# Dense latent attention, six local-attention layers, and a final layer norm

A Trainium2 kernel in raw Bass, and a series of changes to it. Each change is traced through the code, then its result is given.

`dense_attention` loops over four batches and computes 16-head attention with a maximum-subtracted softmax, using bf16 splits of queries and keys. `local_layers` runs 24 turns (six layers times four batches), with a first and a last turn peeled off a `Fori` loop; each turn has eight score steps over 32-wide windows and then a feed-forward block. The Tensor engine does projections, scores, transposes and output products into PSUM tensors, the Scalar engine evacuates and exponentiates, the Vector engine takes maxima and norms, and GpSimd shifts inputs, scales the rotary tables and takes `pow`. Counting semaphores order the engines: the PSUM tensors of the two attention parts are handed over and back through counts, and most same-engine dependences wait on their own increments. `final_layernorm` transposes, normalises and stores the result.

## The inputs

The reference program's inputs, by name, type and shape:

~~~text
L0_attn_x: float32 [4, 512, 128]
L0_attn_Wd_q_w: float32 [128, 64]
L0_attn_Wd_q_b: float32 [64]
L0_attn_Wu_q_w: float32 [64, 128]
L0_attn_Wu_q_b: float32 [128]
L0_attn_Wq_r_w: float32 [64, 128]
L0_attn_Wq_r_b: float32 [128]
L0_attn_Wk_r_w: float32 [128, 128]
L0_attn_Wk_r_b: float32 [128]
L0_attn_Wd_kv_w: float32 [128, 64]
L0_attn_Wd_kv_b: float32 [64]
L0_attn_Wu_k_w: float32 [64, 128]
L0_attn_Wu_k_b: float32 [128]
L0_attn_Wu_v_w: float32 [64, 128]
L0_attn_Wu_v_b: float32 [128]
L0_attn_Wo_w: float32 [128, 128]
L0_attn_Wo_b: float32 [128]
L0_ffn_Wqkv: float32 [6, 128, 3072]
L0_ffn_q_scale: float32 [6, 64]
L0_ffn_k_scale: float32 [6, 64]
L0_ffn_Wo: float32 [6, 1024, 128]
L0_ffn_ln_g: float32 [6, 128]
L0_ffn_ln_b: float32 [6, 128]
L0_ffn_W1: float32 [6, 128, 682]
L0_ffn_b1: float32 [6, 682]
L0_ffn_W2: float32 [6, 341, 128]
L0_ffn_b2: float32 [6, 128]
~~~

## The kernel

This version passes the check below. Parts that the changes do not touch are left out, as marked.

~~~python
from contextlib import ExitStack
import numpy as np
import concourse.bass as bass
from concourse import mybir
F32 = mybir.dt.float32
BF16 = mybir.dt.bfloat16
ACT = mybir.ActivationFunctionType
ALU = mybir.AluOpType
AX = mybir.AxisListType
B, S, D = 4, 512, 128
NT = S // 128
H = 16
HD = D // H
LAT = 64
SCORE_SCALE = 1.0 / float(np.sqrt(np.float32(H + LAT + LAT)))
DEPTH = 6
DH = 64
HP = H // 2
W = 32
QK_SCALE = 8.0
FI = int(D * 4 * 2 / 3)
FC = [min(128, FI - c) for c in range(0, FI, 128)]
EPS = 1e-5
NIT = DEPTH * B
TERMS = 9
ROWS = TERMS * HD
def dense_attention(nc, a, keep):
    q_parts = nc.dram_tensor("q_parts", [3, 128, S], BF16, kind="Internal").ap()
    k_parts = nc.dram_tensor("k_parts", [3, 128, S], BF16, kind="Internal").ap()
    m_parts = nc.dram_tensor("m_parts", [3, H * NT, 128], BF16, kind="Internal").ap()
    with ExitStack() as c:
        def sb(name, shape, dt=F32):
            return c.enter_context(nc.sbuf_tensor(name, shape, dt))
        def sem(name):
            return c.enter_context(nc.semaphore(name))
# ... lines 36 to 51 left out
        V = sb("V", [128, NT, H, 32])
# ... lines 53 to 55 left out
        P = sb("P", [128, 2, 4, NT, S])
# ... lines 57 to 60 left out
        y = sb("y", [128, NT, 128])
        stats = sb("stats_a", [128, NT, 6])
        mv = sb("mv_a", [128, NT, 2])
        rstd = sb("rstd_a", [128, NT])
        ps_d = [c.enter_context(nc.psum_tensor(f"ps_d{i}", [128, S], F32)) for i in range(2)]
        ps_a = [c.enter_context(nc.psum_tensor(f"ps_a{i}", [128, 2, S], F32)) for i in range(2)]
        ps_pv = c.enter_context(nc.psum_tensor("ps_pv", [128, S], F32))
        ps_m = c.enter_context(nc.psum_tensor("ps_m", [128, S], F32))
# ... lines 69 to 73 left out
        pv_full, pv_free = sem("ps_pv_full"), sem("ps_pv_free")
        m_full, m_free = sem("ps_m_full"), sem("ps_m_free")
        s_dve = sem("a_dve_chain")
        s_part = sem("a_parts_split")
        s_scr = sem("a_parts_in_dram")
        s_stack = sem("a_stacked")
        s_nmp = sem("a_negmax_split")
        s_nscr = sem("a_negmax_in_dram")
        s_nrow = [sem(f"a_negmax_rows{g}") for g in range(H // 4)]
        s_stats, s_aggr, s_mv = sem("a_stats_done"), sem("a_aggr_begun"), sem("a_mv_done")
        s_var = sem("a_var_done")
        s_rstd = sem("a_rstd_done")
        s_y = sem("a_y_normalised")
        ND = 7 + H * NT + 1
        NA = 2 + 2 * H + 2
        NM = 8
        G = H // 4
        block = c.enter_context(nc.Block())
        steps = [(0, None, None), (1, None, None), (2, 0, None), (3, 1, 0), (None, 2, 1), (None, 3, 2), (None, None, 3)]
# ... lines 93 to 119 left out
        @block.gpsimd
        def _(pool):
            nc.gpsimd.memset(V[:], 0.0).then_inc(s_const, 1)
            nc.gpsimd.memset(K9[:], 1.0).then_inc(s_const, 1)
            nc.gpsimd.memset(keep.half[:], -0.5).then_inc(s_const, 1)
            pool.wait_ge(s_const, 3)
            nc.gpsimd.memset(V[:, :, :, HD:HD + 1], 1.0).then_inc(s_const, 1)
            with pool.Fori(0, B) as b:
                pool.wait_ge(s_var, b + 1)
                nc.gpsimd.tensor_tensor(rstd[:], mv[:, :, 1], keep.half[:, 0:NT], ALU.pow).then_inc(s_rstd, 1)
        @block.tensor
        def _(pe):
            pe.wait_ge(s_w, 16 * 7)
            pe.wait_ge(s_const, 4)
            with pe.Fori(0, B) as b:
                nd, na, nm = [0], [0], [0]
                def bank_d():
                    k = nd[0]
                    nd[0] += 1
                    pe.wait_ge(d_free, ND * b + k + 1)
                    return ps_d[k % 2]
                def bank_a():
                    k = na[0]
                    na[0] += 1
                    pe.wait_ge(a_free, NA * b + k + 1)
                    return ps_a[k % 2]
                def bank_m():
                    k = nm[0]
                    nm[0] += 1
                    pe.wait_ge(m_free, NM * b + k + 1)
                    return ps_m
# ... lines 151 to 156 left out
                pe.wait_ge(a_free, NA * b + 3)
                nc.tensor.matmul(ps[:, 0, :], wA[:, 0, :], xT[:], start=True, stop=True).then_inc(a_full, 1)
                pe.wait_ge(a_free, NA * b + 4)
                ql, kl = slice(0, LAT), slice(LAT, 2 * LAT)
                for lhsT, rhs in ((wU[ql, 1, :], lat[ql, :]), (wU[ql, 2, :], lat[ql, :]), (wU[ql, 0, :], lat[ql, :]),
                                  (wA[:, 1, :], xT[:]), (wA[:, 2, :], xT[:]), (wU[kl, 0, :], lat[kl, :])):
                    nc.tensor.matmul(bank_d()[:], lhsT, rhs, start=True, stop=True).then_inc(d_full, 1)
                ps = bank_d()
                for t in range(NT):
# ... lines 166 to 169 left out
                def max_scores(h):
                    for t in range(NT):
                        nc.tensor.matmul(bank_d()[:], Q9[0:ROWS, h, 128 * t:128 * t + 128], K9[0:ROWS, h, :],
                                         start=True, stop=True).then_inc(d_full, 1)
                def exp_scores(h):
                    for u in range(2):
                        ps = bank_a()
                        for t in range(2):
                            k0 = 128 * (2 * u + t)
                            last = nc.tensor.matmul(ps[:, t, :], K9[:, h, k0:k0 + 128], Q9[:, h, :], start=True, stop=True)
                        last.then_inc(a_full, 1)
# ... lines 181 to 230 left out
                def full():
                    k = na[0]
                    na[0] += 1
                    act.wait_ge(a_full, NA * b + k + 1)
                    return ps_a[k % 2]
# ... lines 236 to 250 left out
                nc.scalar.copy(oT[:], ps[:, 0, :]).then_inc(a_free, 1)
                ps = full()
                nc.scalar.copy(keep.xF[:, bass.ds(b * S, S)], ps[:, 0, :]).then_inc(a_free, 1)
        @block.vector
        def _(dve):
            dve.sem_inc(d_free, 2)
            dve.sem_inc(m_free, 1)
            dve.wait_ge(s_w, 16 * 7)
            dve.wait_ge(s_const, 4)
            CH = 2 * 4 + G * 3 + 1 + 1
            with dve.Fori(0, B) as b:
                nd, nm, ch = [0], [0], [0]
                def full():
                    k = nd[0]
                    nd[0] += 1
                    dve.wait_ge(d_full, ND * b + k + 1)
                    return ps_d[k % 2]
                def full_m():
                    k = nm[0]
                    nm[0] += 1
                    dve.wait_ge(m_full, NM * b + k + 1)
                    return ps_m
                def then(ins):
                    ch[0] += 1
                    ins.then_inc(s_dve, 1)
                    dve.wait_ge(s_dve, CH * b + ch[0])
                for k in range(2):
                    bias = 1 + 3 * k
                    nc.vector.scalar_tensor_tensor(t_cos[:], full()[:], bcol[:, bias + 1:bias + 2], rope[:, 0, :], ALU.add, ALU.mult).then_inc(d_free, 1)
                    nc.vector.scalar_tensor_tensor(t_sin[:], full()[:], bcol[:, bias + 2:bias + 3], rope[:, 1, :], ALU.add, ALU.mult).then_inc(d_free, 1)
                    dve.wait_ge(d_free, ND * b + 2 + 3 * k + 2)
                    then(nc.vector.tensor_tensor(t_cos[:], t_cos[:], t_sin[:], ALU.add))
                    nc.vector.scalar_tensor_tensor(q_f[:], full()[:], bcol[:, bias:bias + 1], t_cos[:], ALU.add, ALU.add).then_inc(d_free, 1)
                    dve.wait_ge(d_free, ND * b + 2 + 3 * k + 3)
                    then(nc.vector.tensor_copy(part[:, k, 0, :], q_f[:]))
                    then(nc.vector.tensor_tensor(rest[:], q_f[:], part[:, k, 0, :], ALU.subtract))
                    then(nc.vector.tensor_copy(part[:, k, 1, :], rest[:]))
                    nc.vector.tensor_tensor(part[:, k, 2, :], rest[:], part[:, k, 1, :], ALU.subtract).then_inc(s_part, 1)
                ps = full()
# ... lines 290 to 292 left out
                for gm, ge, gv in steps:
                    if gm is not None:
                        for h in range(4 * gm, 4 * gm + 4):
                            for t in range(NT):
                                nc.vector.tensor_reduce(negmax[:, h, t:t + 1], full()[:], AX.X, ALU.max, negate=True).then_inc(d_free, 1)
                        ps = full_m()
                        if gm:
                            dve.wait_ge(s_nscr, 64 * b + 16 * gm)
                        then(nc.vector.tensor_copy(nm_part[:, 0, :], ps[0:4 * NT, 0:128]))
                        nc.vector.tensor_tensor(nm_rest[:], ps[0:4 * NT, 0:128], nm_part[:, 0, :], ALU.subtract).then_inc(m_free, 1)
                        dve.wait_ge(m_free, NM * b + nm[0] + 1)
                        then(nc.vector.tensor_copy(nm_part[:, 1, :], nm_rest[:]))
                        nc.vector.tensor_tensor(nm_part[:, 2, :], nm_rest[:], nm_part[:, 1, :], ALU.subtract).then_inc(s_nmp, 1)
                    if gv is not None:
                        ps = full_m()[:].rearrange("p (t h d) -> p t h d", t=NT, h=4)
                        then(nc.vector.reciprocal(rden[:], ps[:, :, :, HD]))
                        nc.vector.tensor_tensor(o_t[:, :, 4 * gv:4 * gv + 4, :], ps[:, :, :, 0:HD],
                                                rden[:].rearrange("p t (h o) -> p t h o", o=1).broadcast_to([128, NT, 4, HD]),
                                                ALU.mult).then_inc(m_free, 1)
                ps = full()
                nc.vector.tensor_tensor(y[:], ps[:].rearrange("p (t n) -> p t n", t=NT), x_b[:], ALU.add).then_inc(d_free, 1)
                dve.wait_ge(d_free, ND * (b + 1) + 2)
                then(nc.vector.tensor_tensor(y[:], y[:], brow[:, 1:2, :].broadcast_to([128, NT, 128]), ALU.add))
                for t in range(NT):
                    nc.vector.bn_stats(stats[:, t, :], y[:, t, :]).then_inc(s_stats, 1)
                dve.wait_ge(s_stats, NT * (b + 1))
                dve.sem_inc(s_aggr, 1)
                for t in range(NT):
                    nc.vector.bn_aggr(mv[:, t, :], stats[:, t, :]).then_inc(s_mv, 1)
                dve.wait_ge(s_mv, NT * (b + 1))
                nc.vector.tensor_scalar(mv[:, :, 1], mv[:, :, 1], EPS, None, ALU.add).then_inc(s_var, 1)
                dve.wait_ge(s_rstd, b + 1)
                for t in range(NT):
                    nc.vector.tensor_scalar(y[:, t, :], y[:, t, :], mv[:, t, 0:1], rstd[:, t:t + 1],
                                            ALU.subtract, ALU.mult).then_inc(s_y, 1)
                dve.wait_ge(s_y, NT * (b + 1))
                then(nc.vector.tensor_copy(keep.x1[:, bass.ds(b * NT, NT), :], y[:]))
                assert ch[0] == CH, ch
class Uses:
    def __init__(self, per_turn):
        self.per_turn, self.n, self.in_loop = per_turn, 0, 0
    def enter_loop(self, turn):
        self.in_loop, self.entered = turn * self.per_turn, self.n
    def leave_loop(self, turns):
        assert self.n == self.entered + self.per_turn
        self.n, self.in_loop = self.entered + turns * self.per_turn, 0
    def next(self):
        n = self.n
        self.n += 1
        return self.in_loop + n, n
def local_layers(nc, a, keep):
    with ExitStack() as c:
        def sb(name, shape, dt=F32):
            return c.enter_context(nc.sbuf_tensor(name, shape, dt))
        def sem(name):
            return c.enter_context(nc.semaphore(name))
# ... lines 349 to 370 left out
        V = sb("Vw", [128, S // W, HP, DH + 1])
        P = sb("Pl", [128, 2, 8, 2 * W])
        ss_max = sb("ss_max", [128, 8])
        PT = sb("PT", [128, 2, 4, 128])
# ... lines 375 to 377 left out
        xs2 = sb("xs2", [128, S])
        stats = sb("stats", [128, NT, 6])
        mv = sb("mv", [128, NT, 2])
        rstd = sb("rstd", [128, NT])
        xn = sb("xn", [128, NT, D])
# ... lines 383 to 385 left out
        ps_p = [c.enter_context(nc.psum_tensor(f"ps_p{i}", [128, S], F32)) for i in range(2)]
        ps_t = [c.enter_context(nc.psum_tensor(f"ps_t{i}", [128, S], F32)) for i in range(2)]
        ps_s = c.enter_context(nc.psum_tensor("ps_s", [128, 8, 2 * W], F32))
        ps_o = c.enter_context(nc.psum_tensor("ps_o", [128, 2, S], F32))
        ps_f = c.enter_context(nc.psum_tensor("ps_f", [128, S], F32))
        s_c = sem("b_const_loaded")
        s_init = sem("b_init")
        s_initv = sem("b_init_vector")
        ld = {n: sem("ld_" + n) for n in ("wqk", "scales", "wv", "wo", "cols", "w1", "w2")}
        ready = {n: sem("ready_" + n) for n in ld}
        tab_made = sem("tab_made")
        p_full, p_free = sem("ps_p_full"), sem("ps_p_free")
        t_full, t_free = sem("ps_t_full"), sem("ps_t_free")
        f_full, f_free = sem("ps_f_full"), sem("ps_f_free")
        s_full, max_done, sub_done, exp_done = sem("scores_done"), sem("max_done"), sem("sub_done"), sem("exp_done")
        pv_done, rden_done, o_done = sem("pv_done"), sem("rden_done"), sem("o_done")
        xs_done = sem("xs_done")
        sq_done, ss_done, rm_done, rn_done = sem("sq_done"), sem("ss_done"), sem("rm_done"), sem("rn_done")
        nq_done, cos_done, sin_done, rope_done = sem("nq_done"), sem("cos_done"), sem("sin_done"), sem("rope_done")
        xs2_done = sem("xs2_done")
        values_begun, aggr_begun = sem("values_begun"), sem("aggr_begun")
        st_done, mv_done, var_done, rstd_done = sem("stats_done"), sem("mv_done"), sem("var_done"), sem("rstd_done")
        PROJ, TR, FF = 8 * NT, 16 + 8 + 8 + 1 + 3, 6
        block = c.enter_context(nc.Block())
        def turns(engine, body, counters):
            body(0, True, False)
            with engine.Fori(1, NIT - 1) as it:
                for u in counters:
                    u.enter_loop(it - 1)
                body(it, False, False)
            for u in counters:
                u.leave_loop(NIT - 2)
            body(NIT - 1, False, True)
        def ahead(it, t):
            return it + t // NT, t % NT
        @block.sync
        def _(sp):
            sp.dma_start(tab[:], a["tab"]).then_inc(s_c, 16)
            sp.dma_start(mask_f[:], a["mask"]).then_inc(s_c, 16)
            def src(n, layer):
                if n == "scales":
                    return a[n][bass.ds(layer, 1)].rearrange("o k d -> o (k d)").broadcast_to([128, 4 * DH])
                names = "o p " + " ".join("xyz"[:len(a[n].shape) - 2])
                return a[n][bass.ds(layer, 1)].rearrange(names + " -> p (o " + names[4:] + ")")
            def flat(x):
                return x[:] if len(x.shape) == 2 else x[:].rearrange("p a b -> p (a b)")
            dst = {"wqk": wqk, "scales": scales, "wv": wv, "wo": wo, "cols": cols, "w1": w1, "w2": w2}
            used = {"wqk": (p_full, PROJ * B, -4), "scales": (tab_made, NT * B, 0), "wv": (p_full, PROJ * B, 0),
                    "wo": (f_full, FF * B, 1 - FF), "cols": (f_free, FF * B, 1), "w1": (f_full, FF * B, 0), "w2": (f_full, FF * B, 0)}
            def load(layer, first):
                for group in (("wqk", "scales", "wv"), ("wo",), ("cols", "w1", "w2")):
                    for n in group:
                        if not first:
# ... lines 439 to 441 left out
                    for n in group:
                        sp.wait_ge(ld[n], 16 * (layer + 1))
                        sp.sem_inc(ready[n], B)
            load(0, True)
            with sp.Fori(1, DEPTH) as layer:
                load(layer, False)
        @block.gpsimd
        def _(pool):
            nc.gpsimd.memset(xs[:], 0.0).then_inc(s_init, 1)
            nc.gpsimd.memset(kT[:], 0.0).then_inc(s_init, 1)
            nc.gpsimd.memset(V[:], 1.0).then_inc(s_init, 1)
            pool.wait_ge(s_init, 3)
            pool.wait_ge(s_c, 32)
            x = keep.xF
            def shift(it, t):
                it2, t2 = ahead(it, t)
                base = (it2 % B) * S + 128 * t2
                tiles = NT * it + t
                if not (isinstance(tiles, int) and tiles < NT):
                    pool.wait_ge(p_full, 8 * (tiles - 3))
                nc.gpsimd.tensor_copy(xs[0:64, W + 128 * t2:W + 128 * t2 + 128], x[0:64, bass.ds(base, 128)]).then_inc(xs_done, 1)
                pool.wait_ge(xs_done, 2 * tiles + 1)
                skip = 1 if t2 == 0 else 0
                nc.gpsimd.tensor_copy(xs[64:128, W + 128 * t2 + skip:W + 128 * t2 + 128],
                                      x[64:128, bass.ds(base - 1 + skip, 128 - skip)]).then_inc(xs_done, 1)
                pool.wait_ge(xs_done, 2 * tiles + 2)
            def tables(it, t):
                it2, t2 = ahead(it, t)
                tiles = NT * it + t
                if t2 == 0:
                    pool.wait_ge(ready["scales"], it2 + 1)
                if not (isinstance(tiles, int) and tiles == 0):
                    pool.wait_ge(cos_done, tiles)
                    pool.wait_ge(sin_done, 2 * tiles)
                nc.gpsimd.tensor_tensor(st[:], tab[:, t2, :], scales[:], ALU.mult).then_inc(tab_made, 1)
            def norm_and_sin(it, t):
                tiles = NT * it + t
                pool.wait_ge(rm_done, tiles + 1)
                nc.gpsimd.tensor_tensor(rn[:], ss[:], keep.half[:, 0:2 * H], ALU.pow).then_inc(rn_done, 1)
                pool.wait_ge(nq_done, tiles + 1)
                pool.wait_ge(tab_made, tiles + 1)
                if not (isinstance(tiles, int) and tiles == 0):
                    pool.wait_ge(rope_done, tiles)
                n4 = nq[:].rearrange("p (k h) (e d) -> p k h e d", k=2, e=2)
                r4 = rsin[:].rearrange("p (k h) (e d) -> p k h e d", k=2, e=2)
                sin = st[:, 2 * DH:4 * DH].rearrange("p (k o e d) -> p k o e d", k=2, o=1, e=2)
                for e in range(2):
                    nc.gpsimd.tensor_tensor(r4[:, :, :, e, :], n4[:, :, :, 1 - e, :],
                                            sin[:, :, :, e, :].broadcast_to([128, 2, H, DH // 2]), ALU.mult).then_inc(sin_done, 1)
            def shift2(it):
                pool.wait_ge(f_free, FF * it + 2)
                base = (it % B) * S
                nc.gpsimd.tensor_copy(xs2[0:64, :], x[0:64, bass.ds(base, S)]).then_inc(xs2_done, 1)
                pool.wait_ge(xs2_done, 2 * it + 1)
                nc.gpsimd.tensor_copy(xs2[64:128, 1:S], x[64:128, bass.ds(base, S - 1)]).then_inc(xs2_done, 1)
                pool.wait_ge(xs2_done, 2 * it + 2)
            def rstd_of(it):
                pool.wait_ge(var_done, it + 1)
                nc.gpsimd.tensor_tensor(rstd[:], mv[:, :, 1], keep.half[:, 0:NT], ALU.pow).then_inc(rstd_done, 1)
            nc.gpsimd.memset(xs2[:], 0.0).then_inc(s_init, 1)
            pool.wait_ge(s_init, 4)
            for t in range(2):
                shift(0, t)
                tables(0, t)
                norm_and_sin(0, t)
            shift(0, 2)
            def body(it, first, last):
                for s in range(8):
                    t, hh = s // 2, s % 2
                    if s == 3 and not first:
                        shift2(it - 1)
                        rstd_of(it - 1)
                    if hh == 0 and not (last and t + 2 >= NT):
                        tables(it, t + 2)
                        norm_and_sin(it, t + 2)
                    if hh == 1 and not (last and t + 3 >= NT):
                        shift(it, t + 3)
            turns(pool, body, [])
            shift2(NIT - 1)
            rstd_of(NIT - 1)
        @block.tensor
        def _(pe):
            up, ut, uf = Uses(PROJ), Uses(TR), Uses(FF)
# ... lines 525 to 527 left out
            def bank_p():
                n, bank = up.next()
                pe.wait_ge(p_free, n + 1)
                return ps_p[bank % 2]
            copied = {}
            def bank_t(what=None):
                n, bank = ut.next()
                pe.wait_ge(t_free, n + 1)
                copied[what] = n + 3
                return ps_t[bank % 2]
            def bank_f():
                n, _ = uf.next()
                pe.wait_ge(f_free, n + 1)
                return ps_f
            def project_qk(it, t):
                it2, t2 = ahead(it, t)
                if t2 == 0:
                    pe.wait_ge(ready["wqk"], it2 + 1)
                pe.wait_ge(xs_done, 2 * (NT * it + t + 1))
                for j in range(4):
                    nc.tensor.matmul(bank_p()[:], xs[:, W + 128 * t2:W + 128 * t2 + 128], wqk[:, S * j:S * j + S],
                                     start=True, stop=True).then_inc(p_full, 1)
            def project_v(it, t, windows):
                it2, t2 = ahead(it, t)
                if t2 == 0:
                    pe.wait_ge(ready["wv"], it2 + 1)
                for w in windows:
                    ps = bank_p()
                    for e in range(2):
                        last = nc.tensor.matmul(ps[64 * e:64 * e + 64, :], xs[:, 128 * t2 + W * w:128 * t2 + W * w + 2 * W],
                                                wv[:, e, :], start=True, stop=True, skip_group_check=True)
                    last.then_inc(p_full, 1)
            def transpose_qk(it, t):
                pe.wait_ge(rope_done, NT * it + t + 1)
                flat = rot[:].rearrange("p h d -> p (h d)")
                for j in range(4):
                    ps = bank_t()
                    for i in range(4):
                        last = nc.tensor.transpose(ps[:, 128 * i:128 * i + 128], flat[:, S * j + 128 * i:S * j + 128 * i + 128], ident[:])
                    last.then_inc(t_full, 1)
            def scores(it, s):
                t, hh = s // 2, s % 2
                n = 8 * it + s
                if not (isinstance(n, int) and n == 0):
                    pe.wait_ge(sub_done, n)
                nc.tensor.matmul(ps_s[:], ident_b[:], mask[:, 0 if t == 0 else 1, :, :], start=True, stop=False, skip_group_check=True)
                rows = slice(64 * hh, 64 * hh + 64)
                for j in range(8):
                    for w in range(4):
                        q0 = 128 * t + W * w
                        last = nc.tensor.matmul(ps_s[W * w:W * w + W, j, :], qT[rows, j, q0:q0 + W],
                                                kT[rows, j, q0:q0 + 2 * W], start=False, stop=True, skip_group_check=True)
                last.then_inc(s_full, 1)
            def transpose_p(n, bank):
                pe.wait_ge(exp_done, n + 1)
                ps = bank_t("PT")
                for j in range(4):
                    last = nc.tensor.transpose(ps[:, 128 * j:128 * j + 128], P[:, bank, 2 * j:2 * j + 2, :].rearrange("p e k -> p (e k)"), ident[:])
                last.then_inc(t_full, 1)
            def values(it, s):
                t, hh = s // 2, s % 2
                n = 8 * it + s
                pe.wait_ge(t_free, copied["PT"])
                pe.wait_ge(p_free, 2 + 8 * (NT * it + t + 1))
                if not (isinstance(n, int) and n == 0):
                    pe.wait_ge(o_done, n)
                pe.sem_inc(values_begun, 1)
                for j in range(4):
                    for e in range(2):
                        for w in range(4):
                            rows = slice(64 * e, 64 * e + 64)
                            last = nc.tensor.matmul(ps_o[W * w:W * w + W, e, (DH + 1) * j:(DH + 1) * (j + 1)],
                                                    PT[rows, s % 2, j, W * w:W * w + W], V[rows, 4 * t + w, 4 * hh + j, :],
                                                    start=True, stop=True, skip_group_check=True)
                last.then_inc(pv_done, 1)
            def transpose_o(n, bank):
                pe.wait_ge(o_done, n + 1)
                ps = bank_t("oT")
                for j in range(4):
                    last = nc.tensor.transpose(ps[:, 128 * j:128 * j + 128], o[:, bank, j, :, :].rearrange("p e d -> p (e d)"), ident[:])
                last.then_inc(t_full, 1)
            def output_projection(it):
                ps = bank_f()
                pe.wait_ge(ready["wo"], it + 1)
                pe.wait_ge(t_free, copied["oT"])
                for j in range(HP):
                    last = nc.tensor.matmul(ps[:], wo[:, j, :], oT[:, j, :], start=j == 0, stop=j == HP - 1)
                last.then_inc(f_full, 1)
            def ffn_in(it):
                ps = bank_f()
                pe.wait_ge(xs2_done, 2 * (it + 1))
                for t in range(NT):
                    last = nc.tensor.transpose(ps[:, 128 * t:128 * t + 128], xs2[:, 128 * t:128 * t + 128], ident[:])
                last.then_inc(f_full, 1)
            def ffn_norm(it):
                ps = bank_t("xnT")
                pe.wait_ge(f_free, FF * it + 3)
                for t in range(NT):
                    last = nc.tensor.transpose(ps[:, 128 * t:128 * t + 128], xn[:, t, :], ident[:])
                last.then_inc(t_full, 1)
            def ffn_gates(it):
                pe.wait_ge(t_free, copied["xnT"])
                pe.wait_ge(ready["w1"], it + 1)
                for k, m in enumerate(FC):
                    c0 = FI + 128 * k
                    nc.tensor.matmul(bank_t(f"gate{k}")[0:m, :], w1[:, c0:c0 + m], xnT[:], start=True, stop=True).then_inc(t_full, 1)
            def ffn_values(it, k):
                c0, m = 128 * k, FC[k]
                pe.wait_ge(t_free, copied[f"gate{k}"])
                nc.tensor.matmul(bank_f()[0:m, :], w1[:, c0:c0 + m], xnT[:], start=True, stop=True).then_inc(f_full, 1)
            def ffn_out(it):
                ps = bank_f()
                pe.wait_ge(ready["w2"], it + 1)
                for k, m in enumerate(FC):
                    last = nc.tensor.matmul(ps[:], w2[0:m, k, :], hid[0:m, k, :], start=k == 0, stop=k == len(FC) - 1)
                last.then_inc(f_full, 1)
# ... lines 644 to 701 left out
            def full_p():
                n, bank = up.next()
                act.wait_ge(p_full, n + 1)
                return ps_p[bank % 2]
            def full_t():
                n, bank = ut.next()
                act.wait_ge(t_full, n + 1)
                return ps_t[bank % 2]
            def take_qk(it, t):
                tiles = NT * it + t
                if not (isinstance(tiles, int) and tiles == 0):
                    act.wait_ge(nq_done, tiles)
                for j in range(4):
                    nc.scalar.copy(qk[:, 8 * j:8 * j + 8, :], full_p()[:].rearrange("p (h d) -> p h d", d=DH)).then_inc(p_free, 1)
                act.wait_ge(p_free, 2 + 8 * tiles + 4)
                nc.scalar.activation(sq[:], qk[:], ACT.Square).then_inc(sq_done, 1)
            def take_v(it, t, windows):
                _, t2 = ahead(it, t)
                for w in windows:
                    nc.scalar.copy(V[:, 4 * t2 + w, :, 0:DH], full_p()[:].rearrange("p (h d) -> p h d", d=DH)).then_inc(p_free, 1)
            def take_qkT(it, t):
                _, t2 = ahead(it, t)
                for j in range(4):
                    src = full_t()[:].rearrange("p (j q) -> p j q", j=4)
                    dst, c0 = (qT, 0) if j < 2 else (kT, W)
                    nc.scalar.copy(dst[:, 4 * (j % 2):4 * (j % 2) + 4, c0 + 128 * t2:c0 + 128 * t2 + 128], src).then_inc(t_free, 1)
            def exps(n, bank):
                act.wait_ge(sub_done, n + 1)
                nc.scalar.activation(P[:, bank], P[:, bank], ACT.Exp, scale=QK_SCALE).then_inc(exp_done, 1)
            def take_PT(n, bank):
                ps = full_t()
                if not (isinstance(n, int) and n < 2):
                    act.wait_ge(pv_done, n - 1)
                nc.scalar.copy(PT[:, bank], ps[:].rearrange("p (j q) -> p j q", j=4)).then_inc(t_free, 1)
            def take_oT(s):
                t, hh = s // 2, s % 2
                nc.scalar.copy(oT[:, 4 * hh:4 * hh + 4, 128 * t:128 * t + 128],
                               full_t()[:].rearrange("p (j q) -> p j q", j=4)).then_inc(t_free, 1)
            def take_xnT(it):
                ps = full_t()
                act.wait_ge(ready["cols"], it + 1)
                nc.scalar.activation(xnT[:], ps[:], ACT.Identity, bias=cols[:, 1:2], scale=cols[:, 0:1]).then_inc(t_free, 1)
            def gates(it):
                for k, m in enumerate(FC):
                    nc.scalar.activation(gate[0:m, k, :], full_t()[0:m, :], ACT.Gelu, bias=cols[0:m, 6 + k:7 + k]).then_inc(t_free, 1)
# ... lines 747 to 781 left out
        def _(dve):
# ... lines 783 to 789 left out
            def full_f():
                n, _ = uf.next()
                dve.wait_ge(f_full, n + 1)
                return ps_f
            def maxima(it, s):
                n = 8 * it + s
                dve.wait_ge(s_full, n + 1)
                nc.vector.tensor_reduce(ss_max[:], ps_s[:], AX.X, ALU.max).then_inc(max_done, 1)
                dve.wait_ge(max_done, n + 1)
                nc.vector.tensor_tensor(P[:, s % 2], ps_s[:], ss_max[:].rearrange("p (h o) -> p h o", o=1).broadcast_to([128, 8, 2 * W]),
                                        ALU.subtract).then_inc(sub_done, 1)
            def normalise_qk(it, t):
                tiles = NT * it + t
                dve.wait_ge(sq_done, tiles + 1)
                if not (isinstance(tiles, int) and tiles == 0):
                    dve.wait_ge(nq_done, tiles)
                nc.vector.tensor_reduce(ss[:], sq[:], AX.X, ALU.add).then_inc(ss_done, 1)
                dve.wait_ge(ss_done, tiles + 1)
                nc.vector.tensor_scalar(ss[:], ss[:], 1e-24, None, ALU.max).then_inc(rm_done, 1)
# ... lines 809 to 822 left out
            def add_sin(it, t):
                tiles = NT * it + t
                dve.wait_ge(sin_done, 2 * (tiles + 1))
                dve.wait_ge(cos_done, tiles + 1)
                nc.vector.tensor_tensor(rot[:], rot[:], rsin[:], ALU.add).then_inc(rope_done, 1)
            def divide(n, bank):
                dve.wait_ge(pv_done, n + 1)
                v = ps_o[:, :, 0:4 * (DH + 1)].rearrange("p e (j d) -> p e j d", j=4)
                nc.vector.reciprocal(rden[:], v[:, :, :, DH]).then_inc(rden_done, 1)
                dve.wait_ge(rden_done, n + 1)
                nc.vector.tensor_tensor(o[:, bank].rearrange("p j e d -> p e j d"), v[:, :, :, 0:DH],
                                        rden[:].rearrange("p e (j o) -> p e j o", o=1).broadcast_to([128, 2, 4, DH]),
                                        ALU.mult).then_inc(o_done, 1)
            def residual(it):
                ps = full_f()
                cur = x[:, bass.ds((it % B) * S, S)]
                nc.vector.tensor_tensor(cur, ps[:], cur, ALU.add).then_inc(f_free, 1)
            def norm(it):
                ps = full_f()
                for t in range(NT):
                    nc.vector.bn_stats(stats[:, t, :], ps[:, 128 * t:128 * t + 128]).then_inc(st_done, 1)
                dve.wait_ge(st_done, NT * (it + 1))
                dve.sem_inc(aggr_begun, 1)
                for t in range(NT):
                    nc.vector.bn_aggr(mv[:, t, :], stats[:, t, :]).then_inc(mv_done, 1)
                dve.wait_ge(mv_done, NT * (it + 1))
                nc.vector.tensor_scalar(mv[:, :, 1], mv[:, :, 1], EPS, None, ALU.add).then_inc(var_done, 1)
                dve.wait_ge(rstd_done, it + 1)
                for t in range(NT):
                    last = nc.vector.tensor_scalar(xn[:, t, :], ps[:, 128 * t:128 * t + 128], mv[:, t, 0:1], rstd[:, t:t + 1],
                                                   ALU.subtract, ALU.mult)
                last.then_inc(f_free, 1)
            def hidden(it, k):
                m = FC[k]
                ps = full_f()
                nc.vector.scalar_tensor_tensor(hid[0:m, k, :], ps[0:m, :], cols[0:m, 3 + k:4 + k], gate[0:m, k, :],
                                               ALU.add, ALU.mult).then_inc(f_free, 1)
            def ffn_residual(it):
                ps = full_f()
                cur = x[:, bass.ds((it % B) * S, S)]
                nc.vector.scalar_tensor_tensor(cur, ps[:], cols[:, 2:3], cur, ALU.add, ALU.add).then_inc(f_free, 1)
# ... lines 864 to 867 left out
            def body(it, first, last):
                for s in range(8):
                    t, hh = s // 2, s % 2
                    n = 8 * it + s
                    proj = not (last and t + 2 >= NT)
# ... lines 873 to 900 left out
def final_layernorm(nc, a, keep, out):
    with ExitStack() as c:
        y = c.enter_context(nc.sbuf_tensor("y_fin", [128, B * NT, D], F32))
        stats = c.enter_context(nc.sbuf_tensor("stats_c", [128, B * NT, 6], F32))
        mv = c.enter_context(nc.sbuf_tensor("mv_c", [128, B * NT, 2], F32))
        rstd = c.enter_context(nc.sbuf_tensor("rstd_c", [128, B * NT], F32))
        ps = [c.enter_context(nc.psum_tensor(f"ps_c{b}", [128, NT, D], F32)) for b in range(B)]
        s_t, s_y, s_st, s_mv, s_var, s_rstd, s_n, s_out = (c.enter_context(nc.semaphore(n)) for n in (
# ... lines 909 to 911 left out
        def _(pe):
            for b in range(B):
                for t in range(NT):
                    last = nc.tensor.transpose(ps[b][:, t, :], keep.xF[:, b * S + 128 * t:b * S + 128 * t + 128], keep.ident[:])
                last.then_inc(s_t, 1)
        @block.gpsimd
        def _(pool):
            for b in range(B):
                pool.wait_ge(s_var, b + 1)
                nc.gpsimd.tensor_tensor(rstd[:, NT * b:NT * b + NT], mv[:, NT * b:NT * b + NT, 1], keep.half[:, 0:NT],
                                        ALU.pow).then_inc(s_rstd, 1)
        @block.vector
        def _(dve):
            for b in range(B):
# ... lines 926 to 929 left out
                for t in range(NT * b, NT * b + NT):
                    nc.vector.bn_stats(stats[:, t, :], y[:, t, :]).then_inc(s_st, 1)
                dve.wait_ge(s_st, NT * (b + 1))
                for t in range(NT * b, NT * b + NT):
                    nc.vector.bn_aggr(mv[:, t, :], stats[:, t, :]).then_inc(s_mv, 1)
                dve.wait_ge(s_mv, NT * (b + 1))
                nc.vector.tensor_scalar(mv[:, tiles, 1], mv[:, tiles, 1], EPS, None, ALU.add).then_inc(s_var, 1)
                dve.wait_ge(s_rstd, b + 1)
                for t in range(NT * b, NT * b + NT):
# ... lines 939 to 941 left out
        def _(sp):
            for b in range(B):
                sp.wait_ge(s_n, NT * (b + 1))
                sp.dma_start(out[b].rearrange("(t p) d -> p t d", p=128), y[:, NT * b:NT * b + NT, :]).then_inc(s_out, 16)
            sp.wait_ge(s_out, 16 * B)
class Kept:
    pass
def program(nc, a, out):
    with ExitStack() as c:
        keep = Kept()
        keep.ident = c.enter_context(nc.sbuf_tensor("ident", [128, 128], F32))
        keep.half = c.enter_context(nc.sbuf_tensor("minus_half", [128, 128], F32))
        keep.x1 = c.enter_context(nc.sbuf_tensor("x1", [128, B * NT, 128], F32))
        keep.xF = c.enter_context(nc.sbuf_tensor("xF", [128, B * S], F32))
        dense_attention(nc, a, keep)
        local_layers(nc, a, keep)
        final_layernorm(nc, a, keep, out)
def shape_constants():
# ... lines 960 to 979 left out
    tab = np.stack([cos * scale, cos * inv, sin * scale, sin * inv], 1).astype(f)
    tab = tab.reshape(NT, 128, 4 * DH).transpose(1, 0, 2)
    i, j = np.arange(W)[:, None], np.arange(2 * W)[None, :]
    seen = (i <= j) & (j <= i + W)
    mask = np.where(seen, f(0), f(-1e30))
    other = np.tile(mask, (4, 1))
# ... lines 986 to 989 left out
def dense_order():
    return np.arange(D).reshape(H, HD).T.reshape(-1)
def lay_out(v):
    v = {k: np.asarray(x) for k, x in v.items()}
    A, F = (lambda n: v["L0_attn_" + n]), (lambda n: v["L0_ffn_" + n])
# ... lines 995 to 998 left out
    qs = [A("Wu_q_w")[:, p], A("Wq_r_w")[:, p], A("Wq_r_w")[:, p ^ 1]]
    ks = [A("Wu_k_w")[:, p], A("Wu_v_w"), A("Wu_v_w")]
    o["wU"] = np.concatenate([np.stack(qs, 1), np.stack(ks, 1)], 0)
    o["wO"] = A("Wo_w")
    o["bcol"] = np.stack([np.concatenate([A("Wd_q_b"), A("Wd_kv_b")]), A("Wu_q_b")[p], A("Wq_r_b")[p], A("Wq_r_b")[p ^ 1],
                          A("Wu_k_b")[p], A("Wk_r_b")[p], A("Wk_r_b")[p ^ 1]], 1)
    o["brow"] = np.stack([A("Wu_v_b"), A("Wo_b")], 0)
    qkv = F("Wqkv")
    o["wqk"] = qkv[:, :, :2 * H * DH]
    o["wv"] = qkv[:, :, 2 * H * DH:].reshape(DEPTH, D, 4, 2, 2, DH).transpose(0, 1, 3, 4, 2, 5).reshape(DEPTH, D, H * DH)
    o["wo"] = F("Wo").reshape(DEPTH, 4, 2, 2, DH, D).transpose(0, 2, 4, 3, 1, 5).reshape(DEPTH, 128, HP, D)
    o["w1"] = F("W1")
    w2 = np.zeros((DEPTH, 128 * len(FC), D), np.float32)
    w2[:, :FI] = F("W2")
    o["w2"] = w2.reshape(DEPTH, len(FC), 128, D).transpose(0, 2, 1, 3)
    cols = np.zeros((DEPTH, 9, 128), np.float32)
    cols[:, 0], cols[:, 1], cols[:, 2] = F("ln_g"), F("ln_b"), F("b2")
    for k in range(2):
        padded = np.zeros((DEPTH, 384), np.float32)
        padded[:, :FI] = F("b1")[:, FI * k:FI * (k + 1)]
        cols[:, 3 + 3 * k:6 + 3 * k] = padded.reshape(DEPTH, 3, 128)
    o["cols"] = cols.transpose(0, 2, 1)
    q, k = F("q_scale"), F("k_scale")
# ... lines 1022 to 1024 left out
def kernel(**inputs):
    import concourse.bacc as bacc
    from concourse.bass_utils import run_bass_kernel_spmd
    nc = bacc.Bacc("TRN2", target_bir_lowering=False, num_devices=1)
    arrays = lay_out(inputs)
    aps = {n: nc.dram_tensor("in_" + n, x.shape, mybir.dt.from_np(x.dtype), kind="ExternalInput").ap() for n, x in arrays.items()}
    out = nc.dram_tensor("y_out", (B, S, D), F32, kind="ExternalOutput").ap()
    program(nc, aps, out)
    r = run_bass_kernel_spmd(nc, [{"in_" + n: x for n, x in arrays.items()}], core_ids=[0])
    return r.results[0]["y_out"]
~~~

## The check

Each version is built for the chip and then run in the instruction-level simulator with its race detector on. The run must end, and the outputs must be finite and agree with the reference within bounds. A version can fail by a data race (a PSUM bank conflict among them), a semaphore race, a deadlock, NaN or inf, wrong values, a read of memory that it has not written, or a refusal by the build. The simulator fills memory that was never written with NaN and refuses most reads of bytes that still belong to an earlier tile.

## Change 1, to the kernel above

~~~diff
--- before.py
+++ after.py
@@ -80,7 +80,6 @@
         s_nmp = sem("a_negmax_split")
         s_nscr = sem("a_negmax_in_dram")
         s_nrow = [sem(f"a_negmax_rows{g}") for g in range(H // 4)]
-        s_stats, s_aggr, s_mv = sem("a_stats_done"), sem("a_aggr_begun"), sem("a_mv_done")
         s_var = sem("a_var_done")
         s_rstd = sem("a_rstd_done")
         s_y = sem("a_y_normalised")
@@ -257,7 +256,7 @@
             dve.sem_inc(m_free, 1)
             dve.wait_ge(s_w, 16 * 7)
             dve.wait_ge(s_const, 4)
-            CH = 2 * 4 + G * 3 + 1 + 1
+            CH = 2 * 4 + G * 3 + 1 + 2 * NT + 1
             with dve.Fori(0, B) as b:
                 nd, nm, ch = [0], [0], [0]
                 def full():
@@ -314,12 +313,9 @@
                 dve.wait_ge(d_free, ND * (b + 1) + 2)
                 then(nc.vector.tensor_tensor(y[:], y[:], brow[:, 1:2, :].broadcast_to([128, NT, 128]), ALU.add))
                 for t in range(NT):
-                    nc.vector.bn_stats(stats[:, t, :], y[:, t, :]).then_inc(s_stats, 1)
-                dve.wait_ge(s_stats, NT * (b + 1))
-                dve.sem_inc(s_aggr, 1)
-                for t in range(NT):
-                    nc.vector.bn_aggr(mv[:, t, :], stats[:, t, :]).then_inc(s_mv, 1)
-                dve.wait_ge(s_mv, NT * (b + 1))
+                    then(nc.vector.bn_stats(stats[:, t, :], y[:, t, :]))
+                for t in range(NT):
+                    then(nc.vector.bn_aggr(mv[:, t, :], stats[:, t, :]))
                 nc.vector.tensor_scalar(mv[:, :, 1], mv[:, :, 1], EPS, None, ALU.add).then_inc(s_var, 1)
                 dve.wait_ge(s_rstd, b + 1)
                 for t in range(NT):
@@ -403,7 +399,6 @@
         sq_done, ss_done, rm_done, rn_done = sem("sq_done"), sem("ss_done"), sem("rm_done"), sem("rn_done")
         nq_done, cos_done, sin_done, rope_done = sem("nq_done"), sem("cos_done"), sem("sin_done"), sem("rope_done")
         xs2_done = sem("xs2_done")
-        values_begun, aggr_begun = sem("values_begun"), sem("aggr_begun")
         st_done, mv_done, var_done, rstd_done = sem("stats_done"), sem("mv_done"), sem("var_done"), sem("rstd_done")
         PROJ, TR, FF = 8 * NT, 16 + 8 + 8 + 1 + 3, 6
         block = c.enter_context(nc.Block())
@@ -460,11 +455,9 @@
                 if not (isinstance(tiles, int) and tiles < NT):
                     pool.wait_ge(p_full, 8 * (tiles - 3))
                 nc.gpsimd.tensor_copy(xs[0:64, W + 128 * t2:W + 128 * t2 + 128], x[0:64, bass.ds(base, 128)]).then_inc(xs_done, 1)
-                pool.wait_ge(xs_done, 2 * tiles + 1)
                 skip = 1 if t2 == 0 else 0
                 nc.gpsimd.tensor_copy(xs[64:128, W + 128 * t2 + skip:W + 128 * t2 + 128],
                                       x[64:128, bass.ds(base - 1 + skip, 128 - skip)]).then_inc(xs_done, 1)
-                pool.wait_ge(xs_done, 2 * tiles + 2)
             def tables(it, t):
                 it2, t2 = ahead(it, t)
                 tiles = NT * it + t
@@ -492,9 +485,7 @@
                 pool.wait_ge(f_free, FF * it + 2)
                 base = (it % B) * S
                 nc.gpsimd.tensor_copy(xs2[0:64, :], x[0:64, bass.ds(base, S)]).then_inc(xs2_done, 1)
-                pool.wait_ge(xs2_done, 2 * it + 1)
                 nc.gpsimd.tensor_copy(xs2[64:128, 1:S], x[64:128, bass.ds(base, S - 1)]).then_inc(xs2_done, 1)
-                pool.wait_ge(xs2_done, 2 * it + 2)
             def rstd_of(it):
                 pool.wait_ge(var_done, it + 1)
                 nc.gpsimd.tensor_tensor(rstd[:], mv[:, :, 1], keep.half[:, 0:NT], ALU.pow).then_inc(rstd_done, 1)
@@ -571,12 +562,13 @@
                 if not (isinstance(n, int) and n == 0):
                     pe.wait_ge(sub_done, n)
                 nc.tensor.matmul(ps_s[:], ident_b[:], mask[:, 0 if t == 0 else 1, :, :], start=True, stop=False, skip_group_check=True)
-                rows = slice(64 * hh, 64 * hh + 64)
-                for j in range(8):
-                    for w in range(4):
-                        q0 = 128 * t + W * w
-                        last = nc.tensor.matmul(ps_s[W * w:W * w + W, j, :], qT[rows, j, q0:q0 + W],
-                                                kT[rows, j, q0:q0 + 2 * W], start=False, stop=True, skip_group_check=True)
+                for j in range(4):
+                    for e in range(2):
+                        for w in range(4):
+                            q0 = 128 * t + W * w
+                            rows = slice(64 * e, 64 * e + 64)
+                            last = nc.tensor.matmul(ps_s[W * w:W * w + W, 2 * j + e, :], qT[rows, 4 * hh + j, q0:q0 + W],
+                                                    kT[rows, 4 * hh + j, q0:q0 + 2 * W], start=False, stop=True, skip_group_check=True)
                 last.then_inc(s_full, 1)
             def transpose_p(n, bank):
                 pe.wait_ge(exp_done, n + 1)
@@ -591,7 +583,6 @@
                 pe.wait_ge(p_free, 2 + 8 * (NT * it + t + 1))
                 if not (isinstance(n, int) and n == 0):
                     pe.wait_ge(o_done, n)
-                pe.sem_inc(values_begun, 1)
                 for j in range(4):
                     for e in range(2):
                         for w in range(4):
@@ -842,7 +833,6 @@
                 for t in range(NT):
                     nc.vector.bn_stats(stats[:, t, :], ps[:, 128 * t:128 * t + 128]).then_inc(st_done, 1)
                 dve.wait_ge(st_done, NT * (it + 1))
-                dve.sem_inc(aggr_begun, 1)
                 for t in range(NT):
                     nc.vector.bn_aggr(mv[:, t, :], stats[:, t, :]).then_inc(mv_done, 1)
                 dve.wait_ge(mv_done, NT * (it + 1))
@@ -1005,8 +995,8 @@
     o["brow"] = np.stack([A("Wu_v_b"), A("Wo_b")], 0)
     qkv = F("Wqkv")
     o["wqk"] = qkv[:, :, :2 * H * DH]
-    o["wv"] = qkv[:, :, 2 * H * DH:].reshape(DEPTH, D, 4, 2, 2, DH).transpose(0, 1, 3, 4, 2, 5).reshape(DEPTH, D, H * DH)
-    o["wo"] = F("Wo").reshape(DEPTH, 4, 2, 2, DH, D).transpose(0, 2, 4, 3, 1, 5).reshape(DEPTH, 128, HP, D)
+    o["wv"] = qkv[:, :, 2 * H * DH:].reshape(DEPTH, D, HP, 2, DH).transpose(0, 1, 3, 2, 4).reshape(DEPTH, D, H * DH)
+    o["wo"] = F("Wo").reshape(DEPTH, HP, 128, D).transpose(0, 2, 1, 3)
     o["w1"] = F("W1")
     w2 = np.zeros((DEPTH, 128 * len(FC), D), np.float32)
     w2[:, :FI] = F("W2")
~~~

The change folds the dense statistics into the `s_dve` chain, deletes marker semaphores and GpSimd self-waits, regroups heads in `scores`, and reorders `wv` and `wo`. Two things are to be checked: whether each `ps_s` slot's head matches the `wv` and `wo` order without the two row halves colliding in its bank, and whether all accesses to `xs` and `xs2` stay ordered around both copies.

`transpose_qk` and `take_qkT` put head 2J+e in row half `e` of `qT` block J, so slot `2 * j + e` of step `hh` now holds head 8hh+2j+e. The new `wv` and `wo` put that head at slot 4hh+j, half `e`, so the heads match. But `ps_s` is one bank, and for each `w` the `e` = 0 and `e` = 1 matmuls write one quadrant from different row tiles, unordered: a collision.

`xs_done` still counts both copies for `project_qk`. In the prologue, however, the second copy of `shift(0, 0)` starts at partition 64, so Q7 core 0 reads partitions 64 to 79 of `x`. `tables(0, 0)` waits only for `ready["scales"]`, then reads 128 partitions of `tab`, core 4 taking 64 to 79. The Trainium skill ("GPSIMD Engine Reference") says a core starts the next instruction once its own share is done, and core 4 has no share of the copy. Two cores can read one partition group at once: a data race. It precedes the `ps_s` collision, because `scores` needs a `qT` built from this `tab_made`.

Verdict: it fails with a data race.

Result: the version failed with a data race.

~~~text
RaceCondition: Serialization hazard (Pool instruction with Q7 core 0 reading SBUF partitions 64-79 then Pool instruction with Q7 core 4 reading SBUF partitions 64-79): the earlier instruction is Pool instruction #22 and engine Pool is only synchronized with Pool instructions through #20 when the current instruction issues; two Q7 cores both reading, or both writing, the same 16 SBUF partitions at the same time can corrupt data and hang the Pool engine (seen on trn2 hardware). Make the Pool engine wait for the earlier instruction's completion before it issues the current one.
Earlier instruction:
I-1633 :  PL TensorCopy out=[dt.float32@xs_set+34849:[[544, 64], [1, 127]]] in=[dt.float32@xF_set+131072:[[2048, 64], [1, 127]]]  update:S[xs_done]++1
Current instruction:
[cut]
~~~

## Change 2, to the kernel above

~~~diff
--- before.py
+++ after.py
@@ -571,12 +571,13 @@
                 if not (isinstance(n, int) and n == 0):
                     pe.wait_ge(sub_done, n)
                 nc.tensor.matmul(ps_s[:], ident_b[:], mask[:, 0 if t == 0 else 1, :, :], start=True, stop=False, skip_group_check=True)
-                rows = slice(64 * hh, 64 * hh + 64)
-                for j in range(8):
-                    for w in range(4):
-                        q0 = 128 * t + W * w
-                        last = nc.tensor.matmul(ps_s[W * w:W * w + W, j, :], qT[rows, j, q0:q0 + W],
-                                                kT[rows, j, q0:q0 + 2 * W], start=False, stop=True, skip_group_check=True)
+                for j in range(4):
+                    for e in range(2):
+                        for w in range(4):
+                            q0 = 128 * t + W * w
+                            rows = slice(64 * e, 64 * e + 64)
+                            last = nc.tensor.matmul(ps_s[W * w:W * w + W, 2 * j + e, :], qT[rows, 4 * hh + j, q0:q0 + W],
+                                                    kT[rows, 4 * hh + j, q0:q0 + 2 * W], start=False, stop=True, skip_group_check=True)
                 last.then_inc(s_full, 1)
             def transpose_p(n, bank):
                 pe.wait_ge(exp_done, n + 1)
~~~

The change makes `scores` take eight consecutive heads per step, from both 64-row halves of `qT` and `kT`, instead of eight heads from one half. Two things are to be checked: whether the head in each `ps_s` slot is the head whose values `values` reads from `V`, and whether matmuls from the two row halves never write one bank and quadrant of `ps_s` together.

`transpose_qk` turns 128 columns of `rot` into each block, so row half `e` of `qT` block J is head 2J+e, and slot `2 * j + e` now holds head 8hh+2j+e. `values` multiplies that slot by `V[rows, 4 * t + w, 4 * hh + j, :]`, where the untouched `wv` puts head 4j+2e+hh. At `hh` = 0, `j` = 0, `e` = 1 this pairs head 1 with head 2, so wrong values are one fault.

`ps_s` holds 8 × 64 fp32 per partition, 2048 bytes, which is one bank. With `j` = 0 and `w` = 0, the `e` = 0 matmul uses rows 0 to 63 and writes partitions 0 to 31. Four matmuls later the `e` = 1 matmul uses rows 64 to 127 and writes the same partitions, with no wait between. The Trainium skill ("PSUM — Partial Sum Buffer") states that writes from different row tiles of one tiling mode into one bank and quadrant collide, and each has 64 columns. This data race is met in the first `scores`, before any `values` uses a wrong head.

Verdict: it fails with a data race.

Result: the version failed with a data race.

~~~text
PsumBankConflict: PSUM bank conflict (core 0): PE WRITE(ps_s) and the earlier PE WRITE(ps_s) both use PSUM bank 4, partitions 0-31, and nothing orders them: the earlier instruction is PE instruction #1014 and engine PE is only synchronized with PE instructions through #1004. PSUM collision: two Tensor Engine matmuls from different row tiles (stationary operands at SBUF partitions 0 and 64, tiling mode 64x32) write the same PSUM bank quadrant (partitions 0-31 and 0-31) without ordering. The PE array runs different row tiles of one tiling mode concurrently; on trn2 this is NRT error 1004 (PSUM_COLLISION) at 4 or more fp32 columns per matmul and silently wrong sums at 1-2 columns. Order the two with a semaphore wait, or put them on different banks. (neuron-cc's scheduler fences such pairs, in a pass concourse does not run; Tile serializes the accesses to each PSUM bank.)
[cut]
~~~

## Change 3, to the kernel above

~~~diff
--- before.py
+++ after.py
@@ -80,7 +80,6 @@
         s_nmp = sem("a_negmax_split")
         s_nscr = sem("a_negmax_in_dram")
         s_nrow = [sem(f"a_negmax_rows{g}") for g in range(H // 4)]
-        s_stats, s_aggr, s_mv = sem("a_stats_done"), sem("a_aggr_begun"), sem("a_mv_done")
         s_var = sem("a_var_done")
         s_rstd = sem("a_rstd_done")
         s_y = sem("a_y_normalised")
@@ -257,7 +256,7 @@
             dve.sem_inc(m_free, 1)
             dve.wait_ge(s_w, 16 * 7)
             dve.wait_ge(s_const, 4)
-            CH = 2 * 4 + G * 3 + 1 + 1
+            CH = 2 * 4 + G * 3 + 1 + 2 * NT + 1
             with dve.Fori(0, B) as b:
                 nd, nm, ch = [0], [0], [0]
                 def full():
@@ -314,12 +313,9 @@
                 dve.wait_ge(d_free, ND * (b + 1) + 2)
                 then(nc.vector.tensor_tensor(y[:], y[:], brow[:, 1:2, :].broadcast_to([128, NT, 128]), ALU.add))
                 for t in range(NT):
-                    nc.vector.bn_stats(stats[:, t, :], y[:, t, :]).then_inc(s_stats, 1)
-                dve.wait_ge(s_stats, NT * (b + 1))
-                dve.sem_inc(s_aggr, 1)
-                for t in range(NT):
-                    nc.vector.bn_aggr(mv[:, t, :], stats[:, t, :]).then_inc(s_mv, 1)
-                dve.wait_ge(s_mv, NT * (b + 1))
+                    then(nc.vector.bn_stats(stats[:, t, :], y[:, t, :]))
+                for t in range(NT):
+                    then(nc.vector.bn_aggr(mv[:, t, :], stats[:, t, :]))
                 nc.vector.tensor_scalar(mv[:, :, 1], mv[:, :, 1], EPS, None, ALU.add).then_inc(s_var, 1)
                 dve.wait_ge(s_rstd, b + 1)
                 for t in range(NT):
@@ -403,7 +399,6 @@
         sq_done, ss_done, rm_done, rn_done = sem("sq_done"), sem("ss_done"), sem("rm_done"), sem("rn_done")
         nq_done, cos_done, sin_done, rope_done = sem("nq_done"), sem("cos_done"), sem("sin_done"), sem("rope_done")
         xs2_done = sem("xs2_done")
-        values_begun, aggr_begun = sem("values_begun"), sem("aggr_begun")
         st_done, mv_done, var_done, rstd_done = sem("stats_done"), sem("mv_done"), sem("var_done"), sem("rstd_done")
         PROJ, TR, FF = 8 * NT, 16 + 8 + 8 + 1 + 3, 6
         block = c.enter_context(nc.Block())
@@ -464,7 +459,6 @@
                 skip = 1 if t2 == 0 else 0
                 nc.gpsimd.tensor_copy(xs[64:128, W + 128 * t2 + skip:W + 128 * t2 + 128],
                                       x[64:128, bass.ds(base - 1 + skip, 128 - skip)]).then_inc(xs_done, 1)
-                pool.wait_ge(xs_done, 2 * tiles + 2)
             def tables(it, t):
                 it2, t2 = ahead(it, t)
                 tiles = NT * it + t
@@ -591,7 +585,6 @@
                 pe.wait_ge(p_free, 2 + 8 * (NT * it + t + 1))
                 if not (isinstance(n, int) and n == 0):
                     pe.wait_ge(o_done, n)
-                pe.sem_inc(values_begun, 1)
                 for j in range(4):
                     for e in range(2):
                         for w in range(4):
@@ -842,7 +835,6 @@
                 for t in range(NT):
                     nc.vector.bn_stats(stats[:, t, :], ps[:, 128 * t:128 * t + 128]).then_inc(st_done, 1)
                 dve.wait_ge(st_done, NT * (it + 1))
-                dve.sem_inc(aggr_begun, 1)
                 for t in range(NT):
                     nc.vector.bn_aggr(mv[:, t, :], stats[:, t, :]).then_inc(mv_done, 1)
                 dve.wait_ge(mv_done, NT * (it + 1))
~~~

The change moves the dense `bn_stats` and `bn_aggr` onto the `s_dve` chain, deletes five semaphores with their markers, and drops the wait after the second copy in `shift`. Two things are to be checked: whether every later access to those bytes of `xs` stays ordered behind that copy through `xs_done`, and whether `CH` equals the `then` calls of one turn.

Both copies in `shift` increment `xs_done`, and `project_qk` waits for `2 * (NT * it + t + 1)`, so the Tensor engine reads `xs` after both. The next `shift` writes other columns, and a rewrite of the same columns four tiles on first waits on `p_full`. The bytes of `xs` stay ordered.

A dense turn makes 8 `then` calls for the rotary parts, 12 in `steps`, 1 for `brow`, 8 for the statistics and 1 for `keep.x1`. `CH` is 8 + 12 + 1 + 8 + 1 = 30, so it agrees.

The instruction behind the copy decides. In the prologue, the second copy of `shift(0, 0)` starts at partition 64 and uses cores 0 to 3, with core 0 reading partitions 64 to 79 of `x`. `tables(0, 0)` then waits for `ready["scales"]` alone and reads 128 partitions of `tab`. Core 4 had no share of the copy, so it can start on partitions 64 to 79 while core 0 is still there. No byte is shared, but two Q7 cores reading one 16-partition group together is a data race that can corrupt data.

Verdict: it fails with a data race.

Result: the version failed with a data race.

~~~text
RaceCondition: Serialization hazard (Pool instruction with Q7 core 0 reading SBUF partitions 64-79 then Pool instruction with Q7 core 4 reading SBUF partitions 64-79): the earlier instruction is Pool instruction #22 and engine Pool is only synchronized with Pool instructions through #21 when the current instruction issues; two Q7 cores both reading, or both writing, the same 16 SBUF partitions at the same time can corrupt data and hang the Pool engine (seen on trn2 hardware). Make the Pool engine wait for the earlier instruction's completion before it issues the current one.
Earlier instruction:
I-1634 :  PL TensorCopy wait:S[xs_done]>=1 out=[dt.float32@xs_set+34849:[[544, 64], [1, 127]]] in=[dt.float32@xF_set+131072:[[2048, 64], [1, 127]]]  update:S[xs_done]++1
Current instruction:
[cut]
~~~

## Change 4, to the kernel above

This one passes the check and is taken as given; later changes start from it.

~~~diff
--- before.py
+++ after.py
@@ -842,7 +842,6 @@
                 for t in range(NT):
                     nc.vector.bn_stats(stats[:, t, :], ps[:, 128 * t:128 * t + 128]).then_inc(st_done, 1)
                 dve.wait_ge(st_done, NT * (it + 1))
-                dve.sem_inc(aggr_begun, 1)
                 for t in range(NT):
                     nc.vector.bn_aggr(mv[:, t, :], stats[:, t, :]).then_inc(mv_done, 1)
                 dve.wait_ge(mv_done, NT * (it + 1))
~~~

## Change 5, on top of change 4

~~~diff
--- before.py
+++ after.py
@@ -80,7 +80,6 @@
         s_nmp = sem("a_negmax_split")
         s_nscr = sem("a_negmax_in_dram")
         s_nrow = [sem(f"a_negmax_rows{g}") for g in range(H // 4)]
-        s_stats, s_aggr, s_mv = sem("a_stats_done"), sem("a_aggr_begun"), sem("a_mv_done")
         s_var = sem("a_var_done")
         s_rstd = sem("a_rstd_done")
         s_y = sem("a_y_normalised")
@@ -257,7 +256,7 @@
             dve.sem_inc(m_free, 1)
             dve.wait_ge(s_w, 16 * 7)
             dve.wait_ge(s_const, 4)
-            CH = 2 * 4 + G * 3 + 1 + 1
+            CH = 2 * 4 + G * 3 + 1 + 2 * NT + 1
             with dve.Fori(0, B) as b:
                 nd, nm, ch = [0], [0], [0]
                 def full():
@@ -314,12 +313,9 @@
                 dve.wait_ge(d_free, ND * (b + 1) + 2)
                 then(nc.vector.tensor_tensor(y[:], y[:], brow[:, 1:2, :].broadcast_to([128, NT, 128]), ALU.add))
                 for t in range(NT):
-                    nc.vector.bn_stats(stats[:, t, :], y[:, t, :]).then_inc(s_stats, 1)
-                dve.wait_ge(s_stats, NT * (b + 1))
-                dve.sem_inc(s_aggr, 1)
-                for t in range(NT):
-                    nc.vector.bn_aggr(mv[:, t, :], stats[:, t, :]).then_inc(s_mv, 1)
-                dve.wait_ge(s_mv, NT * (b + 1))
+                    then(nc.vector.bn_stats(stats[:, t, :], y[:, t, :]))
+                for t in range(NT):
+                    then(nc.vector.bn_aggr(mv[:, t, :], stats[:, t, :]))
                 nc.vector.tensor_scalar(mv[:, :, 1], mv[:, :, 1], EPS, None, ALU.add).then_inc(s_var, 1)
                 dve.wait_ge(s_rstd, b + 1)
                 for t in range(NT):
@@ -591,7 +587,6 @@
                 pe.wait_ge(p_free, 2 + 8 * (NT * it + t + 1))
                 if not (isinstance(n, int) and n == 0):
                     pe.wait_ge(o_done, n)
-                pe.sem_inc(values_begun, 1)
                 for j in range(4):
                     for e in range(2):
                         for w in range(4):
~~~

The change puts each dense `bn_stats` and `bn_aggr` on the `s_dve` chain, deletes `s_stats`, `s_aggr` and `s_mv`, and removes the `values_begun` increment. Two things are to be checked: whether `CH` equals the number of `then` calls in one turn, so every `s_dve` wait names the right count, and whether `values` stays ordered behind its waits with nothing counting `values_begun`.

One dense turn calls `then` four times for each of two `k`, giving 8. The four `gm` steps give two each and the four `gv` steps one each, giving 12. The `brow` addition is 1, the four `bn_stats` and four `bn_aggr` are 8, and the copy to `keep.x1` is 1. The sum is 30, and `CH` is 8 + 12 + 1 + 8 + 1 = 30, which `assert ch[0] == CH, ch` compares at build time. Each wait for `CH * b + ch[0]` therefore names its own instruction. `CH` is local to the Vector engine's function, and no printed line of another engine waits on `s_dve`. Every `bn_aggr` finds its `stats` slice finished, and the `EPS` addition follows the last `bn_aggr`.

`values` waits for `t_free` at `copied["PT"]`, which covers the Scalar copy into `PT`. It waits for `p_free` at `2 + 8 * (NT * it + t + 1)`, which covers `V`, and, after the first step, for `o_done` at n, which frees `ps_o`. These waits stand before the first matmul, where the marker also stood. The last matmul raises `pv_done`, and matmuls complete in program order. `divide` waits for n+1 of it, and `take_PT` for n-1 before it reuses a `PT` bank. None of these handovers uses `values_begun`, and no printed line waits for it.

Verdict: it passes the check.

Result: the version passed the check.

## Change 6, on top of change 4

~~~diff
--- before.py
+++ after.py
@@ -1004,8 +1004,8 @@
     o["brow"] = np.stack([A("Wu_v_b"), A("Wo_b")], 0)
     qkv = F("Wqkv")
     o["wqk"] = qkv[:, :, :2 * H * DH]
-    o["wv"] = qkv[:, :, 2 * H * DH:].reshape(DEPTH, D, 4, 2, 2, DH).transpose(0, 1, 3, 4, 2, 5).reshape(DEPTH, D, H * DH)
-    o["wo"] = F("Wo").reshape(DEPTH, 4, 2, 2, DH, D).transpose(0, 2, 4, 3, 1, 5).reshape(DEPTH, 128, HP, D)
+    o["wv"] = qkv[:, :, 2 * H * DH:].reshape(DEPTH, D, HP, 2, DH).transpose(0, 1, 3, 2, 4).reshape(DEPTH, D, H * DH)
+    o["wo"] = F("Wo").reshape(DEPTH, HP, 128, D).transpose(0, 2, 1, 3)
     o["w1"] = F("W1")
     w2 = np.zeros((DEPTH, 128 * len(FC), D), np.float32)
     w2[:, :FI] = F("W2")
~~~

The change reorders the host layouts of `wv` and `wo` in `lay_out`, so that heads are grouped as consecutive pairs. Two things are to be checked: whether the head in each slot of `V` is the head whose probabilities `scores` leads `values` to multiply with it, and whether the rows of `wo` follow the head order that `transpose_o` gives `oT`.

`wqk` keeps the natural head order, and `transpose_qk` with `take_qkT` puts head 2J+e in row half `e` of `qT` block J. `scores` still takes `rows = slice(64 * hh, 64 * hh + 64)`, so slot s of step `hh` is head 2s+hh. `transpose_p` takes slots 2j and 2j+1 together, so half `e` of `PT` index `j` is head 4j+2e+hh. The new `wv` is `(HP, 2, DH)` with the pair index moved in front, so `V[rows, 4 * t + w, 4 * hh + j, :]` is head 2(4hh+j)+e = 8hh+2j+e. At `hh` = 0, `j` = 0, `e` = 1, `values` multiplies the probabilities of head 2 by the values of head 1. The two formulas agree only for heads 0 and 15.

`transpose_o` and `take_oT` put the product in rows 64e to 64e+63 of `oT` slot 4hh+j. The new `wo` holds head 8hh+2j+e there, so it follows `V`. Fourteen of sixteen heads are therefore projected as their own while weighted by another head's probabilities. No order between engines changes, so the run ends with finite but wrong values.

Verdict: it gives wrong values.

Result: the version gave wrong values.

~~~text
output 0 (4, 512, 128): relative error 1.327e-01 (under 2e-2 is asked for); farthest at (1, 6, 92): -0.7107987403869629 for 0.0865926742553711
~~~
